# A change to a kernel

A Trainium2 kernel in raw Bass. Each change is traced through the code before it is run; then its result is given, and at the end why.

## The inputs

The reference program's inputs, by name, type and shape:

~~~text
dense_ctx: float32 [512, 16]
ids: int32 [512, 39]
tbl_0: float32 [125000, 16]
tbl_1: float32 [1000, 16]
tbl_2: float32 [1250, 16]
tbl_3: float32 [12500, 16]
tbl_4: float32 [1250, 16]
tbl_5: float32 [1000, 16]
tbl_6: float32 [125000, 16]
tbl_7: float32 [1250, 16]
tbl_8: float32 [1000, 16]
tbl_9: float32 [1000, 16]
tbl_10: float32 [1000, 16]
tbl_11: float32 [12500, 16]
tbl_12: float32 [125000, 16]
tbl_13: float32 [12500, 16]
tbl_14: float32 [1250, 16]
tbl_15: float32 [125000, 16]
tbl_16: float32 [12500, 16]
tbl_17: float32 [1250, 16]
tbl_18: float32 [1250, 16]
tbl_19: float32 [125000, 16]
tbl_20: float32 [1250, 16]
tbl_21: float32 [1250, 16]
tbl_22: float32 [12500, 16]
tbl_23: float32 [1000, 16]
tbl_24: float32 [12500, 16]
tbl_25: float32 [125000, 16]
tbl_26: float32 [1250, 16]
tbl_27: float32 [125000, 16]
tbl_28: float32 [12500, 16]
tbl_29: float32 [125000, 16]
tbl_30: float32 [125000, 16]
tbl_31: float32 [1250, 16]
tbl_32: float32 [1000, 16]
tbl_33: float32 [125000, 16]
tbl_34: float32 [1000, 16]
tbl_35: float32 [125000, 16]
tbl_36: float32 [12500, 16]
tbl_37: float32 [1250, 16]
tbl_38: float32 [12500, 16]
W_top1: float32 [272, 512]
b_top1: float32 [512]
W_top2: float32 [512, 256]
b_top2: float32 [256]
W_top3: float32 [256, 1]
L0_rec_W0: float32 [1521, 128]
L0_rec_W1: float32 [4992, 128]
~~~

## The kernel

This version passes the check below. Parts that the changes do not touch are left out, as marked.

~~~python
from contextlib import ExitStack
import concourse.bass as bass
import concourse.mybir as mybir
import numpy as np
F = 39
D = 16
B = 512
O = 128
P = 128
TILES = B // P
PARTS = 3
R = PARTS * F
PAIRS = F * (F + 1) // 2
PT = 7
REST_T = PT - 1
REST_LO = slice(64, 64 + F)
SELECTS = 3
BASES = ((0, 5, 10, 13, 20), (0, 14, 3, 16, 21), (0, 8, 12, 14, 17))
CHAIN = (1, 3, 0, 2, 4)
LEAD = 2
CH = 512
CB = CH // D
CPT = P // CB
CHUNKS = TILES * CPT
SUBS = CH // P
SB = P // D
GW = F + 1
STEPS = CHUNKS * PT
SPT = CPT * PT
LAG = 5
B_RING = 2
DIRECT = [[1, 3, 5], [], [], []]
WHOLE = 3
Z_LAG = 2
Z_RING = 6
F_RING = 3
RING = LAG + 2
assert RING == PT
LOOK_P = 125
LOOK_CUT = 112
LOOK_MAX = 1250
LOOKS = [19, 19, 8, 8]
LOOK_SPLIT = 9
HALF_B = 5
IDS_GROUP = 4
CUTS = [[19, 34], [26, 33], [22, 31], [22, 31]]
FREE_FIRST = 8
WARM = (6, 4, 4, 2, 2)
PACED_FROM = 40
PACE = (1, 1)
W1_PIECES = 3
COPY_XI = PT - 1 + LAG
TURN_XI = COPY_XI + 2
G_AT = [TURN_XI + 2, TURN_XI + 5]
GPC = len(G_AT)
GS = SUBS // GPC
HB = SB // 2
FILL_A = 4
FILL_B = 3
EMBED_AT = [10, SPT + 2]
SPLIT_AT = [[], [8, 14, 19], [9, 16, 22], [9, 16, 22]]
LINE_AT = [[1, 2, 3], [10, 16, 21], [11, 18, 24], [11, 18, 24]]
X_AT = [[], [21, 22], [23, 24], [23, 24]]
A_AT = [0, 24, 25, 25]
B_AT = [0, 25, 26, 26]
S2_AT = SPT - PT + G_AT[-1] + 1
S2_STEPS = [SPT - 2] * (TILES - 2) + [16]
TOP_AT = [64, 92, 113, 120, 121]
MLP_AT = STEPS + LAG
ZS_AT = [112, 114]
HID1, HID2, DC = 512, 256, 16
H1T, H2T = HID1 // P, HID2 // P
CTX_CHUNK = 6
CTX_AT = 9 * PT
CTX_ROWS = 96
XJ = 2
LAST = MLP_AT + 2 * (H1T + H2T)
def direct(s):
    return s % PT in DIRECT[s // (CPT * PT)]
SPLITS = [sum(not direct(q) for q in range(s)) for s in range(STEPS)]
DIRECT_STEPS = [s for s in range(STEPS) if direct(s)]
def chunk_at(s, offset):
    i, rest = divmod(s - offset, PT)
    return i if rest == 0 and 0 <= i < CHUNKS else None
def build(nc, ids, row_numbers, small_tables, tables, order, dense_t, w0_pair, w0_mirror, w1,
          wt1, bt1, wt2, bt2, wt3, select, ident16, ident32, lines, out):
    f32, bf16, f32r, i32, u8 = mybir.dt.float32, mybir.dt.bfloat16, mybir.dt.float32r, mybir.dt.int32, mybir.dt.uint8
    ACT, ALU = mybir.ActivationFunctionType, mybir.AluOpType
    rows_of = [tables[f].shape[0] for f in order]
    small = sum(n <= LOOK_MAX for n in rows_of)
    blocks_of = [n // LOOK_P for n in rows_of[:small]]
    classes = []
    for n in range(small):
        if classes and blocks_of[n] == blocks_of[classes[-1][0]]:
            classes[-1] = (classes[-1][0], n + 1)
        else:
            classes.append((n, n + 1))
    class_blocks = [blocks_of[lo] for lo, hi in classes]
    assert LOOKS[0] == LOOKS[1] == small and max(LOOKS[2:]) <= min(LOOK_SPLIT, classes[0][1])
    look_banks = [(0, LOOK_SPLIT), (LOOK_SPLIT, small)]
# ... lines 101 to 104 left out
    groups = [list(zip([0] + cuts, cuts + [F])) for cuts in CUTS]
# ... lines 106 to 115 left out
    split_no = {}
    for bt in range(TILES):
# ... lines 118 to 120 left out
    with ctx:
        def sb(name, shape, dt=f32):
            return ctx.enter_context(nc.sbuf_tensor(name, shape, dt))
        def bank(name):
            return ctx.enter_context(nc.psum_tensor(name, [P, 512], f32))
        def sem(name):
            return ctx.enter_context(nc.semaphore(name))
        ids_sb = sb("ids_sb", [P, TILES, F], i32)
        feat = sb("feat", [P, 2, F * D])
        feat_mem = feat[:, :, :].rearrange("p s c -> p (s c)")
        feat_top = feat_mem.bitcast(bf16).rearrange("p (s m d h) -> p s m d h", s=2, d=D, h=2)
        feat_bytes = feat_mem.bitcast(u8).rearrange("p (s c w) -> p s c w", s=2, w=4)
        rest = sb("rest", [P, F * D])
        rest_top = rest[:, :].bitcast(bf16).rearrange("p (m d h) -> p m d h", d=D, h=2)
        parts = sb("parts", [P, D, PARTS, F], bf16)
        ctx_whole = sb("ctx_whole", [CTX_ROWS, 2, B])
        xs = sb("xs", [R, 2, P, D], bf16)
        factors = sb("factors", [P, F_RING, 2, CH])
        sel = sb("sel", [R, SELECTS + 2, P], bf16)
        id16 = sb("id16", [P, P], bf16)
        id32 = sb("id32", [P, P])
        z = sb("z", [P, Z_RING, CH])
        z_hi = sb("z_hi", [P, RING, CH], f32r)
        z_lo = sb("z_lo", [P, RING, CH], f32r)
        w0p = sb("w0p", [P, PT, O])
        w0_hi = sb("w0_hi", [P, PT, O], f32r)
        w0_lo = sb("w0_lo", [P, PT, O], f32r)
        w0_rest = sb("w0_rest", [P, O], f32r)
        xi = sb("xi", [O, CH])
# ... lines 150 to 169 left out
        GATE = [0, 3 * P, B]
# ... lines 171 to 184 left out
        taken = {}
        def lodge(home, size):
            at = taken.get(home, 0)
            taken[home] = at + size
            assert at + size <= homes[home].shape[1]
            return homes[home][:, at:at + size]
        table, table_top, table_bytes = [], [], []
        for (lo, hi), c in zip(classes, class_blocks):
            mem = lodge("g", PARTS * (hi - lo) * c * D)[0:LOOK_P]
            table.append(mem.rearrange("p (k c) -> p k c", k=PARTS))
            table_bytes.append(mem[:, 0:(hi - lo) * c * D].bitcast(u8).rearrange("p (n m w) -> p w n m", w=4, n=hi - lo))
            table_top.append(mem.bitcast(bf16).rearrange("p (k n c d h) -> p k n c d h", k=PARTS, n=hi - lo, d=D, h=2))
        mem = lodge("g", 2 * TILES * F)
        ids_f = mem.rearrange("p (h c) -> p h c", h=2)
        ids_top = mem.bitcast(bf16).rearrange("p (h t f w) -> p h t f w", h=2, t=TILES, w=2)
        look_words = [len(ts) * (hi - lo) * P // 2 for ts, lo, hi in looks]
        ids16 = [lodge(home, words)[0:LOOK_P].bitcast(mybir.dt.int16).rearrange("p (t n b) -> p t n b", t=len(look[0]), b=P)
                 for home, words, look in zip(("g", "factors", "wt1"), look_words, looks)]
        one_hot_mem = [[lodge(home, look_words[k]) for home in names]
                       for k, names in enumerate((("z", "z", "wt2", "z"), ("w1", "w1", "w1", "factors")))]
        for words in look_words[2:]:
            one_hot_mem.append([homes[home][:, at:at + words] for home in ("z", "wt2")
                                for at in range(0, homes[home].shape[1] - words + 1, words)][:look_blocks[2]])
        match_ring = [len(mem) for mem in one_hot_mem]
        one_hot = [[mem[0:LOOK_P].bitcast(bf16).rearrange("p (t n b) -> p t n b", t=len(ts), b=P)
                    for mem in one_hot_mem[k]] for k, (ts, lo, hi) in enumerate(looks)]
        b_bank = [bank(f"b_bank{j}") for j in range(B_RING)]
        l1_bank = [bank(f"l1_bank{j}") for j in range(2)]
        turn_bank = bank("turn_bank")
        g_bank = ctx.enter_context(nc.psum_tensor("g_bank", [P, 2, 512], f32))
        g_banks = [g_bank[:, h, :] for h in range(2)]
        s2_bank = bank("s2_bank")
        turn_banks = [turn_bank[:], g_banks[1], l1_bank[1][:], b_bank[1][:]]
        ids_banks = [turn_bank[:], g_banks[1], g_banks[0], s2_bank[:]]
        looked_banks = [[b[:] for b in b_bank], [b[:] for b in l1_bank], [g_banks[0]], [s2_bank[:]]]
        ids_in = sem("ids_in")
        turner_in = sem("turner_in")
        numbers_in = sem("numbers_in")
        table_in = [sem(f"table_in{k}") for k in range(len(classes))]
        table_split = sem("table_split")
        ids_cast = sem("ids_cast")
        ids_rest = sem("ids_rest")
        ids_turned = sem("ids_turned")
        ids_taken = sem("ids_taken")
        matched = sem("matched")
        looked_up = sem("looked_up")
        embedded = sem("embedded")
        consts_in = sem("consts_in")
        w0_in = sem("w0_in")
        w1_in = sem("w1_in")
        mlp_in = sem("mlp_in")
# ... lines 236 to 242 left out
        rest2 = sem("rest2")
# ... lines 244 to 293 left out
        fill = {job: (k, n) for k, jobs in enumerate(fills) for n, job in enumerate(jobs)}
        def after(sems, *job):
            k, n = fill[job]
            return sems[k], n + 1
        def turn_bank_of(*job):
            return turn_banks[fill[job][0]]
        line_pieces = [sum(len(groups[b]) for b in range(t)) for t in range(TILES + 1)]
        MLP_MM = H1T + H2T + 1
        mlp_bank = [*b_bank, l1_bank[0], s2_bank, *b_bank]
        @block.gpsimd
        def _(pool):
            pool.wait_ge(ids_in, 16)
            sent = 0
            for bt in range(TILES):
                if bt >= 2:
                    pool.wait_ge(*after(turn_filled, "x", bt - 2, XJ - 1))
                    pool.wait_ge(lined, line_pieces[bt - 1])
                for k, (lo, hi) in enumerate(groups[bt]):
                    for n in range(max(lo, LOOKS[bt]), hi):
                        if bt == 0 and sent >= FREE_FIRST:
                            pool.wait_ge(looked_up, sent - FREE_FIRST + 1)
                        if bt and sent >= PACED_FROM:
                            pool.wait_ge(l1_used, (sent - PACED_FROM) * PACE[0] // PACE[1] + 1)
                        nc.gpsimd.indirect_dma_start(
                            feat[:, bt % 2, n * D:(n + 1) * D], None, tables[order[n]],
                            bass.IndirectOffsetOnAxis(ids_sb[:, bt, order[n]:order[n] + 1], 0)
                        ).then_inc(gathered[bt, k], 16)
                        sent += 1
        @block.sync
        def _(sp):
            def bring_table(k):
                for lo, hi in ((0, LOOK_CUT), (LOOK_CUT, LOOK_P)):
                    sp.dma_start(table[k][lo:hi, 0, :], small_tables[k][lo:hi, :]).then_inc(table_in[k], 16)
            sp.dma_start(ids_sb[:], ids).then_inc(ids_in, 16)
            sp.dma_start(id16[:], ident16).then_inc(turner_in, 16)
            sp.dma_start(numbers[:], row_numbers).then_inc(numbers_in, 16)
            bring_table(0)
            for k in range(1, len(classes)):
                bring_table(k)
            sp.dma_start(id32[:], ident32).then_inc(consts_in, 16)
            sp.dma_start(sel[:], select).then_inc(consts_in, 16)
            sp.dma_start(w0p[:], w0_pair.rearrange("t p o -> p t o")).then_inc(w0_in, 16)
            sp.dma_start(w0m, w0_mirror.rearrange("t p o -> p t o")).then_inc(w0_in, 16)
            def spread_lines(bt):
                sp.wait_ge(lined, line_pieces[bt + 1])
                sp.dma_start(lines[bt], line[:, bt % 2, :, :]).then_inc(line_out[bt], 16)
                sp.wait_ge(line_out[bt], 16)
                if bt >= 2:
                    sp.wait_ge(g_summed, CPT * GPC * (bt - 1))
                for b in range(SB):
                    sp.dma_start(diag[b * D:(b + 1) * D, bt % 2, :, b % HB, :],
                                 lines[bt, b::SB].rearrange("r d m -> d r m")).then_inc(diag_in[bt % 2], 16)
            sp.wait_ge(zeroed, 4)
            sp.wait_ge(ones_set, 1)
            for i in range(CHUNKS):
                if i:
                    sp.wait_ge(l1_used, PT * (i - 1) + 1)
                if i % CPT == 0:
                    spread_lines(i // CPT)
                if i == CTX_CHUNK:
                    sp.wait_ge(ctx_zeroed, 1)
                    for lo in range(0, CTX_ROWS, 32):
                        sp.dma_start(ctx_whole[lo:lo + DC, 0, :], dense_t).then_inc(ctx_in, 16)
                        sp.dma_start(ctx_whole[lo:lo + DC, 1, :], wt1[2 * P:2 * P + DC, :]).then_inc(ctx_in, 16)
                if i < W1_PIECES:
                    if i == 0:
                        sp.wait_ge(looked_up, first_match[-1])
                    m = slice(i * F // W1_PIECES, (i + 1) * F // W1_PIECES)
                    sp.dma_start(w1_sb[:, m, :], w1.rearrange("(m n) o -> n m o", n=O)[:, m, :]).then_inc(w1_in, 16)
                if i == W1_PIECES:
                    sp.dma_start(wt1_sb[:], wt1[0:2 * P, :].rearrange("(k p) h -> p k h", p=P)).then_inc(mlp_in, 16)
                    sp.dma_start(wt2_sb[:], wt2.rearrange("(k p) h -> p k h", p=P)).then_inc(mlp_in, 16)
                    sp.dma_start(wt3_sb[:], wt3).then_inc(mlp_in, 16)
                    sp.dma_start(bt1_sb[:], bt1).then_inc(mlp_in, 16)
                    sp.dma_start(bt2_sb[:], bt2).then_inc(mlp_in, 16)
            sp.wait_ge(y_copied, 2)
            sp.dma_start(out.rearrange("b o -> o b"), y_sb[:]).then_inc(y_out, 16)
            sp.wait_ge(y_out, 16)
        @block.scalar
        def _(act):
            def take_x(bt, k, first=0, signal=None):
                end = CB if signal else P
                act.wait_ge(*after(turn_filled, "x", bt, k))
                nc.scalar.activation(
                    xs[:, bt % 2, first:end, k * D // XJ:(k + 1) * D // XJ],
                    turn_bank_of("x", bt, k)[0:R, :].bitcast(bf16).rearrange("p (d b) -> p b d", b=P)[:, first:end, :],
                    ACT.Copy).then_inc(signal or turn_taken[fill["x", bt, k][0]], 1)
            def take_factor(name, i):
                act.wait_ge(*after(turn_filled, name, i, 0))
                if i >= F_RING:
                    act.wait_ge(product, PT * (i - F_RING + 1))
                k = fill[name, i, 0][0]
                nc.scalar.activation(factors[:, i % F_RING, "ab".index(name), :], turn_banks[k],
                                     ACT.Copy).then_inc(turn_taken[k], 1)
            def keep_line(bt, k):
                lo, hi = groups[bt][k]
                if bt >= 2:
                    act.wait_ge(line_out[bt - 2], 16)
                act.wait_ge(rest1, split_no[bt, k] + 1)
                nc.scalar.activation(line[:, bt % 2, :, lo:hi],
                                     feat[:, bt % 2, lo * D:hi * D].rearrange("p (m d) -> p d m", d=D),
                                     ACT.Copy).then_inc(lined, 1)
            def take_ids(job):
                t, j = ids_jobs[job]
                lo, hi = ids_groups[t][j]
                act.wait_ge(ids_turned, job + 1)
                k = next(k for k, look in enumerate(looks) if t in look[0] and look[1] <= lo < look[2])
                nc.scalar.activation(ids16[k][:, looks[k][0].index(t), lo - looks[k][1]:hi - looks[k][1], :],
                                     ids_banks[job % len(ids_banks)][0:LOOK_P, 0:(hi - lo) * P].rearrange(
                                         "p (n b) -> p n b", b=P),
                                     ACT.Copy).then_inc(ids_taken, 1)
            def split_table(k, first, end):
                act.wait_ge(table_in[k], 32)
                nc.scalar.activation(table_top[k][:, 1:PARTS, :, first:end, :, 1].rearrange("p k n c d -> p k n (c d)"),
                                     table_bytes[k][:, 0:2, :, first * D:end * D], ACT.Copy).then_inc(table_split, 1)
            def embed(t):
                if t < 2:
                    act.wait_ge(looked_up, first_match[2])
                    banks = look_banks
                else:
                    act.wait_ge(looked_up, first_match[-1])
                    banks = [(0, LOOKS[t])]
                    act.wait_ge(*after(turn_filled, "x", t - 2, XJ - 1))
                    act.wait_ge(lined, line_pieces[t - 1])
                for bank, (lo, hi) in enumerate(banks):
                    found = looked_banks[t][bank][:, 0:(hi - lo) * PARTS * D].rearrange("p (n k d) -> p n k d", k=PARTS, d=D)
                    nc.scalar.activation(feat_top[:, t % 2, lo:hi, :, 1], found[:, :, 0, :], ACT.Copy)
                    nc.scalar.activation(
                        feat_bytes[:, t % 2, lo * D:hi * D, 0:2].rearrange("p (n d) w -> p n w d", d=D),
                        found[:, :, 1:PARTS, :], ACT.Copy).then_inc(embedded, 1)
            def keep_top(bt, k):
                lo, hi = groups[bt][k]
                if lo < LOOKS[bt]:
                    act.wait_ge(embedded, embeds[bt])
                if hi > LOOKS[bt]:
                    act.wait_ge(gathered[bt, k], 16 * (hi - max(lo, LOOKS[bt])))
                if bt:
                    act.wait_ge(*after(turn_filled, "x", bt - 1, XJ - 1))
                nc.scalar.activation(parts[:, :, 0, lo:hi], feat_top[:, bt % 2, lo:hi, :, 1].rearrange("p m d -> p d m"),
                                     ACT.Copy).then_inc(kept, 1)
            def keep_next(bt, k):
                lo, hi = groups[bt][k]
                act.wait_ge(rest1, split_no[bt, k] + 1)
                nc.scalar.activation(parts[:, :, 1, lo:hi], rest_top[:, lo:hi, :, 1].rearrange("p m d -> p d m"),
                                     ACT.Copy).then_inc(kept, 1)
            act.wait_ge(ids_in, 16)
            nc.scalar.activation(ids_f[:, 0, :], ids_sb[:, :, :].rearrange("p t f -> p (t f)"),
                                 ACT.Copy).then_inc(ids_cast, 1)
            for job in range(ids_done[0]):
                take_ids(job)
            split_table(0, 0, class_blocks[0])
            for job in range(ids_done[0], ids_done[1]):
                take_ids(job)
            split_table(1, 0, HALF_B)
            split_table(1, HALF_B, class_blocks[1])
            for job in range(ids_done[1], len(ids_jobs)):
                take_ids(job)
            def zero_diag(i):
                for h in range(2):
                    r = slice(h * CPT * SUBS // 2, (h + 1) * CPT * SUBS // 2)
                    nc.scalar.activation(diag[:, i, r, :, :].rearrange("p r b m -> p r (b m)"),
                                         z1[:, 0:HB * GW].unsqueeze(1).broadcast_to([P, CPT * SUBS // 2, HB * GW]),
                                         ACT.Copy).then_inc(zeroed, 1)
            act.wait_ge(zero_src, 1)
            zero_diag(0)
            zero_diag(1)
            act.wait_ge(w0_summed, 1)
            nc.scalar.activation(w0_hi[:], w0p[:], ACT.Copy).then_inc(w0_rounded, 1)
            embed(0)
            keep_top(0, 0)
# ... lines 464 to 472 left out
            def round_z(s):
                if direct(s):
                    return
                at = SPLITS[s] % Z_RING
                act.wait_ge(product, s + 1)
                if s >= RING:
                    act.wait_ge(l1_used, s - RING + 1)
                nc.scalar.activation(z_hi[:, s % RING, :], z[:, at, :], ACT.Copy).then_inc(rounded, 1)
            def take_g(j):
                bt, n = divmod(j, CPT * GPC)
                act.wait_ge(g_summed, j + 1)
                if bt >= 2 and n == 0:
                    act.wait_ge(s2_done, bt - 1)
                    act.wait_ge(z_copied, 2 * (bt - 1))
                to = g[:, bt % 2, :, n * GS * SB:(n + 1) * GS * SB]
                nc.scalar.activation(to.rearrange("p m (k q) -> p m k q", k=2),
                                     g_bank[:, :, 0:GS * HB * GW].rearrange("p k (q m) -> p m k q", m=GW),
                                     ACT.Copy).then_inc(g_copied, 1)
            def take_xi(i):
                act.wait_ge(l1_used, PT * (i + 1))
                if i:
                    act.wait_ge(xi_turned, i)
                nc.scalar.activation(xi[:], l1_bank[i % 2][:], ACT.Copy).then_inc(xi_copied, 1)
            def take_xit(i):
                act.wait_ge(xi_turned, i + 1)
                if i >= 2:
                    act.wait_ge(g_summed, GPC * (i - 1))
                nc.scalar.activation(xit[:, i % 2, :], l1_bank[i % 2][:], ACT.Copy).then_inc(xit_copied, 1)
            def relu(m, k):
                lo, hi = GATE[m:m + 2]
                if m == 0 and k == 0:
                    act.wait_ge(mlp_in, 16 * 5)
                    act.wait_ge(s2_done, TILES - 1)
                act.wait_ge(mlp_mm, MLP_MM * m + k + 1)
                h, bias, j = (h1, bt1_sb, k) if k < H1T else (h2, bt2_sb, k - H1T)
                nc.scalar.activation(h[:, j, lo:hi], mlp_bank[k][:, 0:hi - lo], ACT.Relu,
                                     bias=bias[:, j:j + 1]).then_inc(mlp_act, 1)
            for s in range(LAST):
# ... lines 511 to 560 left out
                if s >= MLP_AT and (s - MLP_AT) % 2 == 0 and (s - MLP_AT) // 2 < H1T + H2T:
# ... lines 562 to 565 left out
                    if k < H1T:
                        act.wait_ge(mlp_act, k + 1)
                        nc.scalar.activation(h1_hi[k], h1[:, k, 0:early], ACT.Copy).then_inc(h1_rounded, 1)
            for k in range(H1T + H2T):
                relu(1, k)
        @block.vector
        def _(dve):
            def rest_hi(bt, k):
                lo, hi = groups[bt][k]
                cols = slice(lo * D, hi * D)
                if lo < LOOKS[bt]:
                    dve.wait_ge(embedded, embeds[bt])
                if hi > LOOKS[bt]:
                    dve.wait_ge(gathered[bt, k], 16 * (hi - max(lo, LOOKS[bt])))
                if bt:
                    dve.wait_ge(rest2, split_no[bt - 1, len(groups[bt - 1]) - 1] + 1)
                    dve.wait_ge(kept, 2 * split_no[bt, 0])
                top = feat_top[:, bt % 2, lo:hi, :, 1].rearrange("p m d -> p (m d)")
                nc.vector.tensor_sub(rest[:, cols], feat[:, bt % 2, cols], top).then_inc(rest1, 1)
            def rest_mid(bt, k):
                lo, hi = groups[bt][k]
                dve.wait_ge(rest1, split_no[bt, k] + 1)
                if bt:
                    dve.wait_ge(*after(turn_filled, "x", bt - 1, XJ - 1))
                nc.vector.tensor_sub(parts[:, :, 2, lo:hi],
                                     rest[:, lo * D:hi * D].rearrange("p (m d) -> p d m", d=D),
                                     rest_top[:, lo:hi, :, 1].rearrange("p m d -> p d m")).then_inc(rest2, 1)
            nc.vector.memset(z1[:, 0:SB * GW], 0.0).then_inc(zero_src, 1)
            nc.vector.memset(line[:, :, :, F:GW], 1.0).then_inc(ones_set, 1)
            def match(k, first, end):
                t, lo, hi = looks[k]
                first_number = sum(class_blocks[:look_class[k]])
                for c in range(first, end):
                    if c == 0:
                        dve.wait_ge(ids_taken, ids_done[k])
                    if k == 2 and c == 0:
                        dve.wait_ge(looked_up, first_match[1])
                    if c >= match_ring[k]:
                        dve.wait_ge(looked_up, first_match[k] + c - match_ring[k] + 1)
                    nc.vector.tensor_scalar(one_hot[k][c % match_ring[k]].rearrange("p t n b -> p (t n b)"),
                                            ids16[k].rearrange("p t n b -> p (t n b)"),
                                            numbers[0:LOOK_P, first_number + c:first_number + c + 1], None,
                                            ALU.is_equal).then_inc(matched, 1)
            def split_w0():
                dve.wait_ge(w0_rounded, 1)
                nc.vector.tensor_sub(w0_lo[:], w0p[:], w0_hi[:].bitcast(f32)).then_inc(w0_summed, 1)
                high, low = (numbers[:, k:k + 1] for k in (sum(class_blocks), sum(class_blocks) + 1))
                nc.vector.tensor_scalar(w0_rest[:], w0_hi[:, REST_T, :].bitcast(f32), high, None,
                                        ALU.mult).then_inc(w0_split, 1)
                dve.wait_ge(w0_summed, 2)
                dve.wait_ge(w0_split, 1)
                nc.vector.scalar_tensor_tensor(w0_rest[:], w0_lo[:, REST_T, :].bitcast(f32), low, w0_rest[:].bitcast(f32),
                                               ALU.mult, ALU.add).then_inc(w0_split, 1)
            dve.wait_ge(ids_cast, 1)
            nc.vector.tensor_sub(ids_f[:, 1, :], ids_f[:, 0, :],
                                 ids_top[:, 0, :, :, 1].rearrange("p t f -> p (t f)")).then_inc(ids_rest, 1)
            dve.wait_ge(numbers_in, 16)
            for k in range(2):
                match(k, 0, look_blocks[k])
            dve.wait_ge(w0_in, 32)
            nc.vector.tensor_add(w0p[:], w0p[:], w0m).then_inc(w0_summed, 1)
            if late:
                match(2, 0, look_blocks[2])
            split_w0()
            for k in range(len(groups[0])):
                rest_hi(0, k)
                rest_mid(0, k)
            def take_x(first, end, signal):
                dve.wait_ge(*after(turn_filled, "x", 0, 1))
                nc.vector.tensor_copy(
                    xs[:, 0, first:end, D // XJ:D],
                    turn_bank_of("x", 0, 1)[0:R, :].bitcast(bf16).rearrange("p (d b) -> p b d", b=P)[:, first:end, :]
                ).then_inc(signal, 1)
            take_x(0, CB, chunk0_taken)
            dve.wait_ge(*after(turn_filled, "b", 0, 0))
            nc.vector.tensor_copy(factors[:, 0, 1, :], b_bank[1][:]).then_inc(turn_taken[3], 1)
            def multiply(s):
                i, u = divmod(s, PT)
# ... lines 644 to 659 left out
                else:
                    dve.wait_ge(selected, SELECTS * i + j + 1)
                    other = b_bank[(SELECTS * i + j) % B_RING][:]
                nc.vector.tensor_tensor(target, one, other, ALU.mult).then_inc(product, 1)
            def rest_z(s):
                if direct(s):
                    return
                dve.wait_ge(rounded, SPLITS[s] + 1)
                if s >= RING:
                    dve.wait_ge(l1_used, s - RING + 1)
                low, rows = (z_lo, slice(0, P)) if s % PT != REST_T else (z_hi, REST_LO)
                nc.vector.tensor_sub(low[rows, s % RING, :], z[rows, SPLITS[s] % Z_RING, :],
                                     z_hi[rows, s % RING, :].bitcast(f32)).then_inc(remainder, 1)
            def copy_pooled(bt):
                dve.wait_ge(g_copied, CPT * GPC * (bt + 1))
                if bt == 0:
                    dve.wait_ge(zeroed, 4)
                nc.vector.tensor_copy(z1[:, bt * P:(bt + 1) * P], g[:, bt % 2, F, :]).then_inc(z_copied, 1)
            def copy_z(bt):
                dve.wait_ge(s2_done, bt + 1)
                nc.vector.tensor_copy(z2[:, bt * P:(bt + 1) * P], s2_bank[:, 0:P]).then_inc(z_copied, 1)
            for s in range(LAST):
# ... lines 682 to 688 left out
                if s == CTX_CHUNK * PT:
                    nc.vector.memset(ctx_whole[:], 0.0).then_inc(ctx_zeroed, 1)
                if s == CTX_AT + 1:
                    dve.wait_ge(ctx_rounded, 2)
# ... lines 693 to 703 left out
                for j, at in enumerate(TOP_AT[1:3]):
                    if s == at:
                        dve.wait_ge(top_rounded, 1)
                        if j:
                            dve.wait_ge(l1_used, STEPS - PT + 3)
                        nc.vector.tensor_sub(wt1_lo[j], wt1_sb[:, j, :], wt1_hi[:, j, :].bitcast(f32)).then_inc(top_split, 1)
                if s == TOP_AT[4]:
                    dve.wait_ge(top_rounded, 2)
                    dve.wait_ge(l1_used, STEPS - PT + 5)
                    nc.vector.tensor_sub(wt2_lo, wt2_sb[:], wt2_hi.bitcast(f32)).then_inc(top_split, 1)
                for j, (at, part) in enumerate(zip(ZS_AT, (z1, z2))):
                    if s == at:
                        dve.wait_ge(zs_rounded, j + 1)
                        nc.vector.tensor_sub(zs_lo[j], part[:, 0:early], zs_hi[j].bitcast(f32)).then_inc(zs_split, 1)
                if s >= MLP_AT and (s - MLP_AT) % 2 == 0 and (s - MLP_AT) // 2 < H1T:
                    k = (s - MLP_AT) // 2
                    dve.wait_ge(h1_rounded, k + 1)
                    nc.vector.tensor_sub(h1_lo[k], h1[:, k, 0:early], h1_hi[k].bitcast(f32)).then_inc(h1_split, 1)
                tile, k = divmod(s - S2_AT, SPT)
                if 0 <= tile < TILES - 1 and k == 1:
# ... lines 724 to 728 left out
            for m in range(2):
                lo, hi = GATE[m:m + 2]
                dve.wait_ge(mlp_mm, MLP_MM * (m + 1))
                nc.vector.tensor_copy(y_sb[:, lo:hi], l1_bank[1][0:1, lo:hi]).then_inc(y_copied, 1)
        @block.tensor
        def _(pe):
            def turn_ids(job):
                t, j = ids_jobs[job]
                lo, hi = ids_groups[t][j]
                if job >= len(ids_banks):
                    pe.wait_ge(ids_taken, job - len(ids_banks) + 1)
                for n in range(lo, hi):
                    for h in range(2):
                        last = nc.tensor.matmul(ids_banks[job % len(ids_banks)][0:LOOK_P, (n - lo) * P:(n - lo + 1) * P],
                                                ids_top[:, h, t, order[n]:order[n] + 1, 1].broadcast_to([P, LOOK_P]),
                                                id16[:], start=h == 0, stop=h == 1)
                last.then_inc(ids_turned, 1)
            def look_up(k, first, end):
                ts, lo, hi = looks[k]
                for c in range(first, end):
                    pe.wait_ge(matched, first_match[k] + c + 1)
                    for j, t in enumerate(ts):
                        banks = look_banks if t < 2 else [(0, LOOKS[t])]
                        for n in range(lo, hi):
                            bank = next(x for x, b in enumerate(banks) if b[0] <= n < b[1])
                            at = (n - banks[bank][0]) * PARTS * D
                            last = nc.tensor.matmul(looked_banks[t][bank][:, at:at + PARTS * D],
                                                    one_hot[k][c % match_ring[k]][:, j, n - lo, :],
                                                    table_top[look_class[k]][:, :, n - lo, c, :, 1],
                                                    start=(t, bank) not in opened,
                                                    stop=c == look_blocks[k] - 1 and n == banks[bank][1] - 1)
                            opened.add((t, bank))
                    last.then_inc(looked_up, 1)
            def turn_free(*job):
                k, n = fill[job]
                if n:
                    pe.wait_ge(turn_taken[k], n)
            def turn_x(bt, k):
                turn_free("x", bt, k)
                if k == 0:
                    pe.wait_ge(rest2, split_no[bt, len(groups[bt]) - 1] + 1)
                    pe.wait_ge(kept, 2 * (split_no[bt, len(groups[bt]) - 1] + 1))
                bank16 = turn_bank_of("x", bt, k).bitcast(bf16)
                for j in range(D // XJ):
                    last = nc.tensor.transpose(bank16[0:R, j * P:(j + 1) * P],
                                               parts[:, k * D // XJ + j, :, :].rearrange("p k m -> p (k m)"),
                                               id16[:])
                last.then_inc(turn_filled[fill["x", bt, k][0]], 1)
            def features_there(i):
                bt, c = divmod(i, CPT)
                if i == 0:
                    pe.wait_ge(chunk0_taken, XJ)
                elif c == 0 or i == 1:
                    for k in range(XJ):
                        pe.wait_ge(*after(turn_taken, "x", bt, k))
            def columns(bt, c):
                return xs[:, bt % 2, c * CB:(c + 1) * CB, :].rearrange("p b d -> p (b d)")
            def fill_factor(name, i):
                turn_free(name, i, 0)
                features_there(i)
                k = fill[name, i, 0][0]
                nc.tensor.matmul(turn_banks[k], sel[:, SELECTS + "ab".index(name), :], columns(i // CPT, i % CPT),
                                 start=True, stop=True).then_inc(turn_filled[k], 1)
            def select(i, j):
                q = SELECTS * i + j
                if j == 0:
                    features_there(i)
                if q >= B_RING:
                    before, number = divmod(q - B_RING, SELECTS)
                    pe.wait_ge(product, PT * before + 2 * number + 2)
                elif q == 1:
                    pe.wait_ge(*after(turn_taken, "b", 0, 0))
                nc.tensor.matmul(b_bank[q % B_RING][:], sel[:, j, :], columns(*divmod(i, CPT)),
                                 start=True, stop=True).then_inc(selected, 1)
            def layer1(s):
                i, u = divmod(s, PT)
                bank, t = l1_bank[i % 2], s % RING
                if s == 0:
                    pe.wait_ge(w0_split, 2)
                if direct(s):
                    pe.wait_ge(product, s + 1)
                else:
                    pe.wait_ge(remainder, SPLITS[s] + 1)
                if u == 0 and i >= 2:
                    pe.wait_ge(xit_copied, i - 1)
                if direct(s):
                    nc.tensor.matmul(bank[:], w0p[:, t, :], direct_z[:, (s - SPLITS[s]) % WHOLE, :],
                                     start=u == 0, stop=False).then_inc(l1_used, 1)
                elif u == REST_T:
                    nc.tensor.matmul(bank[:], w0_rest[:], z_hi[:, t, :], start=False, stop=True).then_inc(l1_used, 1)
                else:
                    nc.tensor.matmul(bank[:], w0_hi[:, t, :], z_hi[:, t, :], start=u == 0, stop=False)
                    nc.tensor.matmul(bank[:], w0_hi[:, t, :], z_lo[:, t, :], start=False, stop=False)
                    nc.tensor.matmul(bank[:], w0_lo[:, t, :], z_hi[:, t, :],
                                     start=False, stop=False).then_inc(l1_used, 1)
            def turn_xi(i):
                pe.wait_ge(xi_copied, i + 1)
                for r in range(SUBS):
                    last = nc.tensor.transpose(l1_bank[i % 2][:, r * P:(r + 1) * P], xi[:, r * P:(r + 1) * P], id32[:])
                last.then_inc(xi_turned, 1)
# ... lines 829 to 849 left out
            def layer2(bt, first, end):
# ... lines 851 to 862 left out
                if end == F:
                    last.then_inc(s2_done, 1)
            def split_mlp1(k):
                o = mlp_bank[k][:, 0:early]
                h = slice(k * P, (k + 1) * P)
                nc.tensor.matmul(o, wt1c_sb[:, h], dt_sb[:, 0:early], start=True, stop=False)
                for j in range(2):
                    nc.tensor.matmul(o, wt1_hi[:, j, h], zs_hi[j], start=False, stop=False)
                    nc.tensor.matmul(o, wt1_hi[:, j, h], zs_lo[j], start=False, stop=False)
                    last = nc.tensor.matmul(o, wt1_lo[j][:, h], zs_hi[j], start=False, stop=j == 1)
                last.then_inc(mlp_mm, 1)
            def split_mlp2(k):
                o = mlp_bank[H1T + k][:, 0:early]
                h = slice(k * P, (k + 1) * P)
                for kk in range(H1T):
                    if k == 0:
                        if kk == 0:
                            pe.wait_ge(top_split, 3)
                        pe.wait_ge(h1_split, kk + 1)
                    nc.tensor.matmul(o, wt2_hi[:, kk, h], h1_hi[kk], start=kk == 0, stop=False)
                    nc.tensor.matmul(o, wt2_hi[:, kk, h], h1_lo[kk], start=False, stop=False)
                    last = nc.tensor.matmul(o, wt2_lo[:, kk, h], h1_hi[kk], start=False, stop=kk == H1T - 1)
                last.then_inc(mlp_mm, 1)
            def mlp1(m, k, first=True, second=True):
                lo, hi = GATE[m:m + 2]
                o = mlp_bank[k][:, 0:hi - lo]
                h = slice(k * P, (k + 1) * P)
                if first:
                    if m:
                        pe.wait_ge(mlp_act, (H1T + H2T))
                    nc.tensor.matmul(o, wt1c_sb[:, h], dt_sb[:, lo:hi], start=True, stop=False)
                    nc.tensor.matmul(o, wt1_sb[:, 0, h], z1[:, lo:hi], start=False, stop=False)
                if second:
                    nc.tensor.matmul(o, wt1_sb[:, 1, h], z2[:, lo:hi], start=False, stop=True).then_inc(mlp_mm, 1)
            def mlp2(m, k):
                lo, hi = GATE[m:m + 2]
                for kk in range(H1T):
                    if k == 0:
                        pe.wait_ge(mlp_act, (H1T + H2T) * m + kk + 1)
                    last = nc.tensor.matmul(mlp_bank[H1T + k][:, 0:hi - lo], wt2_sb[:, kk, k * P:(k + 1) * P],
                                            h1[:, kk, lo:hi], start=kk == 0, stop=kk == H1T - 1)
                last.then_inc(mlp_mm, 1)
            def mlp3(m):
                lo, hi = GATE[m:m + 2]
                if m:
                    pe.wait_ge(y_copied, 1)
                for k in range(H2T):
                    pe.wait_ge(mlp_act, (H1T + H2T) * m + H1T + k + 1)
                    last = nc.tensor.matmul(l1_bank[1][0:1, lo:hi], wt3_sb[:, k:k + 1], h2[:, k, lo:hi],
                                            start=k == 0, stop=k == H2T - 1)
                last.then_inc(mlp_mm, 1)
            def keep_warm(n, bank):
                for _ in range(n):
                    nc.tensor.matmul(bank[:], sel[:, 0, :], sel[:, 0:4, :].rearrange("p q c -> p (q c)"),
                                     start=True, stop=True)
            opened = set()
            pe.wait_ge(turner_in, 16)
            pe.wait_ge(ids_rest, 1)
            for job in range(8):
                turn_ids(job)
            pe.wait_ge(table_split, 1)
            look_up(0, 0, 2)
            for job in range(8, ids_done[1]):
                turn_ids(job)
            look_up(0, 2, look_blocks[0])
            middle = (ids_done[1] + len(ids_jobs) + 1) // 2
            for job in range(ids_done[1], middle):
                turn_ids(job)
            pe.wait_ge(table_split, 2)
            look_up(1, 0, 3)
            for job in range(middle, len(ids_jobs)):
                turn_ids(job)
            look_up(1, 3, HALF_B)
            pe.wait_ge(table_split, 3)
            look_up(1, HALF_B, look_blocks[1])
            pe.wait_ge(ids_taken, len(ids_jobs))
            if late:
                look_up(2, 0, look_blocks[2])
            pe.wait_ge(consts_in, 32)
            pe.wait_ge(embedded, embeds[0])
            keep_warm(WARM[0], b_bank[0])
            for k in range(len(groups[0]) - 1):
                pe.wait_ge(rest2, split_no[0, k] + 1)
                keep_warm(WARM[1 + k], b_bank[0])
            for k in range(XJ):
                turn_x(0, k)
            keep_warm(WARM[3], b_bank[0])
            pe.wait_ge(embedded, embeds[1])
            fill_factor("a", 0)
            fill_factor("b", 0)
            select(0, 0)
            for s in range(LAST):
                bt, v = divmod(s, SPT)
                i, u = divmod(s + LEAD, PT)
                if i < CHUNKS and u in (0, 2, 4):
                    select(i, u // 2)
# ... lines 959 to 966 left out
                        g_block(GPC * i + r)
                tile, k = divmod(s - S2_AT, SPT)
                if 0 <= tile < TILES - 1 and k < S2_STEPS[tile]:
                    layer2(tile, F * k // S2_STEPS[tile], F * (k + 1) // S2_STEPS[tile])
                if (i := chunk_at(s, FILL_B)) is not None and (i + 1) % CPT:
                    fill_factor("b", i + 1)
                if (i := chunk_at(s, FILL_A)) is not None and (i + 1) % CPT:
                    fill_factor("a", i + 1)
                if s < LAG:
                    keep_warm(WARM[4], l1_bank[0])
                if LAG <= s < STEPS + LAG:
                    layer1(s - LAG)
                if bt + 1 < TILES and v == A_AT[bt + 1]:
                    fill_factor("a", CPT * (bt + 1))
                if bt + 1 < TILES and v == B_AT[bt + 1]:
                    fill_factor("b", CPT * (bt + 1))
                if s >= MLP_AT and (s - MLP_AT) % 2 == 0 and (s - MLP_AT) // 2 < H1T + H2T:
                    k = (s - MLP_AT) // 2
                    if k == 0:
# ... lines 986 to 1034 left out
def _batches():
    return np.arange(B).reshape(-1, GS, 2, HB).transpose(0, 2, 1, 3).reshape(-1)
def _selections(factors):
    s = np.zeros((R, SELECTS + 2, P), np.float32)
    for q in range(SELECTS + 2):
        for p in range(P):
            if factors[q, p] >= 0:
                s[factors[q, p]::F, q, p] = 1.0
    return s
def kernel(**inputs):
# ... lines 1045 to 1049 left out
    order = sorted(range(F), key=lambda f: rows[f])
# ... lines 1051 to 1058 left out
            w0_mirror[t, p] = w0[m * F + n]
    small = [n for n in sorted(rows) if n <= LOOK_MAX]
    assert all(n % LOOK_P == 0 for n in small)
    blocks = sorted({n // LOOK_P for n in small})
    row_numbers = np.zeros((P, sum(blocks) + 2), np.float32)
    row_numbers[0:LOOK_P, 0:sum(blocks)] = np.concatenate(
        [np.arange(LOOK_P * c).reshape(LOOK_P, c) for c in blocks], axis=1)
    row_numbers[:, sum(blocks)], row_numbers[:, sum(blocks) + 1] = ~second, second
    arrays = {
        "ids": np.ascontiguousarray(a["ids"].reshape(TILES, P, F).transpose(1, 0, 2)),
        "dense_t": np.ascontiguousarray(a["dense_ctx"][_batches()].T),
        "w0_pair": w0_pair,
        "w0_mirror": w0_mirror,
        "w1": a["L0_rec_W1"],
        "wt1": a["W_top1"],
        "bt1": np.ascontiguousarray(a["b_top1"].reshape(H1T, P).T),
        "wt2": a["W_top2"],
        "bt2": np.ascontiguousarray(a["b_top2"].reshape(H2T, P).T),
        "wt3": np.ascontiguousarray(a["W_top3"].reshape(H2T, P).T),
        "row_numbers": row_numbers,
        "select": _selections(factors).astype(ml_dtypes.bfloat16),
        "ident16": np.eye(P, dtype=ml_dtypes.bfloat16),
        "ident32": np.eye(P, dtype=np.float32),
    }
    for k, c in enumerate(blocks):
        arrays[f"small_{k}"] = np.concatenate([a[f"tbl_{f}"].reshape(LOOK_P, c * D) for f in order
                                               if rows[f] == LOOK_P * c], axis=1)
    arrays.update({f"tbl_{f}": a[f"tbl_{f}"] for f in range(F)})
    nc = bacc.Bacc("TRN2", target_bir_lowering=False, num_devices=1)
    aps = {k: nc.dram_tensor(k, v.shape, mybir.dt.from_np(v.dtype), kind="ExternalInput").ap()
           for k, v in arrays.items()}
    tables = [aps.pop(f"tbl_{f}") for f in range(F)]
    small_tables = [aps.pop(f"small_{k}") for k in range(len(blocks))]
    lines = nc.dram_tensor("lines", (TILES, P, D, GW), mybir.dt.float32, kind="Internal").ap()
    out = nc.dram_tensor("y", (B, 1), mybir.dt.float32, kind="ExternalOutput").ap()
# ... lines 1094 to 1097 left out
~~~

## The check

Each version is built for the chip and then run in the instruction-level simulator with its race detector on. The run must end, and the outputs must be finite and agree with the reference within bounds. A version can fail by a data race, a semaphore race, a deadlock, NaN or inf, wrong values, a read of memory that it has not written, or a refusal by the build. The simulator fills memory that was never written with NaN and refuses most reads of bytes that still belong to an earlier tile.

## Change 1, to the kernel above

~~~diff
--- before.py
+++ after.py
@@ -45,9 +45,10 @@
 IDS_GROUP = 4
 CUTS = [[19, 34], [26, 33], [22, 31], [22, 31]]
 FREE_FIRST = 8
-WARM = (6, 4, 4, 2, 2)
-PACED_FROM = 40
-PACE = (1, 1)
+WARM = (6, 3, 2)
+BETWEEN, BETWEEN_FROM = 2, 13
+PACED_FROM = 26
+PACE = (7, 8)
 W1_PIECES = 3
 COPY_XI = PT - 1 + LAG
 TURN_XI = COPY_XI + 2
@@ -83,11 +84,13 @@
     i, rest = divmod(s - offset, PT)
     return i if rest == 0 and 0 <= i < CHUNKS else None
 def build(nc, ids, row_numbers, small_tables, tables, order, dense_t, w0_pair, w0_mirror, w1,
-          wt1, bt1, wt2, bt2, wt3, select, ident16, ident32, lines, out):
-    f32, bf16, f32r, i32, u8 = mybir.dt.float32, mybir.dt.bfloat16, mybir.dt.float32r, mybir.dt.int32, mybir.dt.uint8
+          wt1, bt1, wt2, bt2, wt3, select, ident_half, ident16, ident32, lines, out):
+    f32, bf16, f16, f32r, i32, u8 = (mybir.dt.float32, mybir.dt.bfloat16, mybir.dt.float16, mybir.dt.float32r,
+                                     mybir.dt.int32, mybir.dt.uint8)
     ACT, ALU = mybir.ActivationFunctionType, mybir.AluOpType
     rows_of = [tables[f].shape[0] for f in order]
     small = sum(n <= LOOK_MAX for n in rows_of)
+    assert LOOK_MAX <= 2048
     blocks_of = [n // LOOK_P for n in rows_of[:small]]
     classes = []
     for n in range(small):
@@ -137,6 +140,7 @@
         xs = sb("xs", [R, 2, P, D], bf16)
         factors = sb("factors", [P, F_RING, 2, CH])
         sel = sb("sel", [R, SELECTS + 2, P], bf16)
+        id_half = sb("id_half", [P, P], f16)
         id16 = sb("id16", [P, P], bf16)
         id32 = sb("id32", [P, P])
         z = sb("z", [P, Z_RING, CH])
@@ -194,9 +198,7 @@
             table.append(mem.rearrange("p (k c) -> p k c", k=PARTS))
             table_bytes.append(mem[:, 0:(hi - lo) * c * D].bitcast(u8).rearrange("p (n m w) -> p w n m", w=4, n=hi - lo))
             table_top.append(mem.bitcast(bf16).rearrange("p (k n c d h) -> p k n c d h", k=PARTS, n=hi - lo, d=D, h=2))
-        mem = lodge("g", 2 * TILES * F)
-        ids_f = mem.rearrange("p (h c) -> p h c", h=2)
-        ids_top = mem.bitcast(bf16).rearrange("p (h t f w) -> p h t f w", h=2, t=TILES, w=2)
+        ids_half = lodge("g", TILES * (small + 1) // 2).bitcast(f16)[:, 0:TILES * small].rearrange("p (t f) -> p t f", t=TILES)
         look_words = [len(ts) * (hi - lo) * P // 2 for ts, lo, hi in looks]
         ids16 = [lodge(home, words)[0:LOOK_P].bitcast(mybir.dt.int16).rearrange("p (t n b) -> p t n b", t=len(look[0]), b=P)
                  for home, words, look in zip(("g", "factors", "wt1"), look_words, looks)]
@@ -223,7 +225,6 @@
         table_in = [sem(f"table_in{k}") for k in range(len(classes))]
         table_split = sem("table_split")
         ids_cast = sem("ids_cast")
-        ids_rest = sem("ids_rest")
         ids_turned = sem("ids_turned")
         ids_taken = sem("ids_taken")
         matched = sem("matched")
@@ -312,11 +313,13 @@
                     for n in range(max(lo, LOOKS[bt]), hi):
                         if bt == 0 and sent >= FREE_FIRST:
                             pool.wait_ge(looked_up, sent - FREE_FIRST + 1)
+                        if bt and sent < PACED_FROM:
+                            pool.wait_ge(looked_up, BETWEEN * (sent - BETWEEN_FROM))
                         if bt and sent >= PACED_FROM:
                             pool.wait_ge(l1_used, (sent - PACED_FROM) * PACE[0] // PACE[1] + 1)
                         nc.gpsimd.indirect_dma_start(
                             feat[:, bt % 2, n * D:(n + 1) * D], None, tables[order[n]],
-                            bass.IndirectOffsetOnAxis(ids_sb[:, bt, order[n]:order[n] + 1], 0)
+                            bass.IndirectOffsetOnAxis(ids_sb[:, bt, n:n + 1], 0)
                         ).then_inc(gathered[bt, k], 16)
                         sent += 1
         @block.sync
@@ -325,11 +328,12 @@
                 for lo, hi in ((0, LOOK_CUT), (LOOK_CUT, LOOK_P)):
                     sp.dma_start(table[k][lo:hi, 0, :], small_tables[k][lo:hi, :]).then_inc(table_in[k], 16)
             sp.dma_start(ids_sb[:], ids).then_inc(ids_in, 16)
-            sp.dma_start(id16[:], ident16).then_inc(turner_in, 16)
+            sp.dma_start(id_half[:], ident_half).then_inc(turner_in, 16)
             sp.dma_start(numbers[:], row_numbers).then_inc(numbers_in, 16)
             bring_table(0)
             for k in range(1, len(classes)):
                 bring_table(k)
+            sp.dma_start(id16[:], ident16).then_inc(consts_in, 16)
             sp.dma_start(id32[:], ident32).then_inc(consts_in, 16)
             sp.dma_start(sel[:], select).then_inc(consts_in, 16)
             sp.dma_start(w0p[:], w0_pair.rearrange("t p o -> p t o")).then_inc(w0_in, 16)
@@ -437,8 +441,7 @@
                 nc.scalar.activation(parts[:, :, 1, lo:hi], rest_top[:, lo:hi, :, 1].rearrange("p m d -> p d m"),
                                      ACT.Copy).then_inc(kept, 1)
             act.wait_ge(ids_in, 16)
-            nc.scalar.activation(ids_f[:, 0, :], ids_sb[:, :, :].rearrange("p t f -> p (t f)"),
-                                 ACT.Copy).then_inc(ids_cast, 1)
+            nc.scalar.activation(ids_half, ids_sb[:, :, 0:small], ACT.Copy).then_inc(ids_cast, 1)
             for job in range(ids_done[0]):
                 take_ids(job)
             split_table(0, 0, class_blocks[0])
@@ -616,9 +619,6 @@
                 dve.wait_ge(w0_split, 1)
                 nc.vector.scalar_tensor_tensor(w0_rest[:], w0_lo[:, REST_T, :].bitcast(f32), low, w0_rest[:].bitcast(f32),
                                                ALU.mult, ALU.add).then_inc(w0_split, 1)
-            dve.wait_ge(ids_cast, 1)
-            nc.vector.tensor_sub(ids_f[:, 1, :], ids_f[:, 0, :],
-                                 ids_top[:, 0, :, :, 1].rearrange("p t f -> p (t f)")).then_inc(ids_rest, 1)
             dve.wait_ge(numbers_in, 16)
             for k in range(2):
                 match(k, 0, look_blocks[k])
@@ -738,10 +738,9 @@
                 if job >= len(ids_banks):
                     pe.wait_ge(ids_taken, job - len(ids_banks) + 1)
                 for n in range(lo, hi):
-                    for h in range(2):
-                        last = nc.tensor.matmul(ids_banks[job % len(ids_banks)][0:LOOK_P, (n - lo) * P:(n - lo + 1) * P],
-                                                ids_top[:, h, t, order[n]:order[n] + 1, 1].broadcast_to([P, LOOK_P]),
-                                                id16[:], start=h == 0, stop=h == 1)
+                    last = nc.tensor.matmul(ids_banks[job % len(ids_banks)][0:LOOK_P, (n - lo) * P:(n - lo + 1) * P],
+                                            ids_half[:, t, n:n + 1].broadcast_to([P, LOOK_P]), id_half[:],
+                                            start=True, stop=True)
                 last.then_inc(ids_turned, 1)
             def look_up(k, first, end):
                 ts, lo, hi = looks[k]
@@ -917,7 +916,7 @@
                                      start=True, stop=True)
             opened = set()
             pe.wait_ge(turner_in, 16)
-            pe.wait_ge(ids_rest, 1)
+            pe.wait_ge(ids_cast, 1)
             for job in range(8):
                 turn_ids(job)
             pe.wait_ge(table_split, 1)
@@ -941,12 +940,10 @@
             pe.wait_ge(consts_in, 32)
             pe.wait_ge(embedded, embeds[0])
             keep_warm(WARM[0], b_bank[0])
-            for k in range(len(groups[0]) - 1):
-                pe.wait_ge(rest2, split_no[0, k] + 1)
-                keep_warm(WARM[1 + k], b_bank[0])
+            pe.wait_ge(rest2, split_no[0, len(groups[0]) - 2] + 1)
+            keep_warm(WARM[1], b_bank[0])
             for k in range(XJ):
                 turn_x(0, k)
-            keep_warm(WARM[3], b_bank[0])
             pe.wait_ge(embedded, embeds[1])
             fill_factor("a", 0)
             fill_factor("b", 0)
@@ -973,7 +970,7 @@
                 if (i := chunk_at(s, FILL_A)) is not None and (i + 1) % CPT:
                     fill_factor("a", i + 1)
                 if s < LAG:
-                    keep_warm(WARM[4], l1_bank[0])
+                    keep_warm(WARM[2], l1_bank[0])
                 if LAG <= s < STEPS + LAG:
                     layer1(s - LAG)
                 if bt + 1 < TILES and v == A_AT[bt + 1]:
@@ -1065,7 +1062,7 @@
         [np.arange(LOOK_P * c).reshape(LOOK_P, c) for c in blocks], axis=1)
     row_numbers[:, sum(blocks)], row_numbers[:, sum(blocks) + 1] = ~second, second
     arrays = {
-        "ids": np.ascontiguousarray(a["ids"].reshape(TILES, P, F).transpose(1, 0, 2)),
+        "ids": np.ascontiguousarray(a["ids"][:, order].reshape(TILES, P, F).transpose(1, 0, 2)),
         "dense_t": np.ascontiguousarray(a["dense_ctx"][_batches()].T),
         "w0_pair": w0_pair,
         "w0_mirror": w0_mirror,
@@ -1077,6 +1074,7 @@
         "wt3": np.ascontiguousarray(a["W_top3"].reshape(H2T, P).T),
         "row_numbers": row_numbers,
         "select": _selections(factors).astype(ml_dtypes.bfloat16),
+        "ident_half": np.eye(P, dtype=np.float16),
         "ident16": np.eye(P, dtype=ml_dtypes.bfloat16),
         "ident32": np.eye(P, dtype=np.float32),
     }
~~~

### Trace

1. Hunks in order.
- Constants: WARM shrinks to three entries, BETWEEN=2 and BETWEEN_FROM=13 are new, PACED_FROM goes 40→26, PACE becomes 7/8.
- `build` signature: adds `ident_half`, `f16` and an assert on LOOK_MAX.
- SBUF: new `id_half` [128,128] f16. `ids_f`/`ids_top` in home "g" are replaced by `ids_half`.
- Semaphore `ids_rest` removed.
- Pool: new `looked_up` wait; the index column becomes `n`.
- SP: `id_half` now signals `turner_in`; the `id16` DMA moves later and signals `consts_in`.
- ACT: one cast of `ids_sb[:, :, 0:small]` into `ids_half`.
- DVE: the id subtraction is gone.
- PE: `turn_ids` uses one matmul per feature, the start wait is on `ids_cast`, and warm-up waits and matmuls are trimmed.
- Host: ids columns permuted by `order`; `ident_half` array added.

2. Space and shape of `ids_half`. The assert `LOOKS[0] == LOOKS[1] == small` gives small = 19. The lodge takes 4*20//2 = 40 words, or 80 halves; the view uses 0:76, split as 4 by 19. Input `ids_sb[:, :, 0:small]` is [128,4,19], so the shapes match. The old lodge was 2*4*39 = 312 words, so "g" needs less. `id_half` adds 256 bytes per partition, which is small.

3. Are fp16 ids exact? Small tables have at most 1250 rows, so ids stay below 1250, and fp16 holds integers up to 2048. Each output of `turn_ids` is a sum with a single nonzero product (the identity), accumulated in fp32. The value is exact, and `start=True, stop=True` per column range suits disjoint, non-accumulating outputs. Both operands are fp16 in SBUF and the output is fp32 in PSUM. This closes.

4. Do the columns agree? The host writes `a["ids"][:, order]`, so column n holds feature order[n]. Pool gathers `tables[order[n]]` with `ids_sb[:, bt, n:n + 1]`, and `turn_ids` reads `ids_half[:, t, n:n + 1]`. The two printed readers are both converted. The `ident_half` argument reaches `build` through lines left out; `aps` contains it by name.

5. Who orders `ids_half` and `id_half`? ACT waits `ids_in` 16, casts, and increments `ids_cast`. PE waits `turner_in` 16 (the single `id_half` DMA) and `ids_cast` 1. Both are full counts. Removing the DVE subtraction removes its `ids_cast` wait, but DVE's first match still waits `ids_taken`, which follows ids_turned and so the cast. `ids_rest` has no printed user left. This closes.

6. Pool waits. Tile 0 sends n = 19..38, so sent = 0..19. Tile 1 is sent 20..39. For sent 20 the wait is looked_up 2*7 = 14; for sent 25 it is 2*12 = 24. Does looked_up reach 24? Look 0 and look 1 cover classes 0 and 1, and look 2 takes class 0 again; the total is 2*b0 + b1. The inputs list gives small tables of 1000 and 1250 rows, so b0 = 8 and b1 = 10. With b1 at 10 at most (1250/125), b0 = 7 or more is needed. `looks` is left out, so this remains a small uncertainty. None of the printed lookups waits for tile 1's gathers, so there is no cycle.

7. Paced waits. sent 26 needs l1_used 1; sent 39 needs 13*7//8+1 = 12, reached by layer1 at s = 16. Group 2 of tile 1 is split at 19 by SPLIT_AT, so it is in time. Tile 2 group 0 ends at sent 53: 27*7//8+1 = 24, s = 28, split at 28+9 = 37. Tile 2's last is sent 70: 44*7//8+1 = 39, s = 43, split at 50. Tile 3's last is sent 101: 75*7//8+1 = 66, s = 70, split at 56+22 = 78. Tile 3 group 0 ends at sent 84: 51, s = 55, split at 65. No cycle.

8. Warm-up changes. PE formerly waited rest2 for groups 0 and 1 in turn; now it waits for group 1 only, and the count is monotone. `turn_x(0, 0)` still waits for the last group's rest2 and kept. `keep_warm(WARM[0], b_bank[0])` still follows `embedded`, embeds[0]. The WARM indexes 0, 1, 2 fit three entries. This closes.

9. `consts_in`. SP now issues three DMAs on it:
`sp.dma_start(id16[:], ident16).then_inc(consts_in, 16)`, then `id32`, then `sel`. The sum is 48, where the kernel above had two DMAs and a sum of 32. The only printed wait is the unchanged context line `pe.wait_ge(consts_in, 32)`. Is 32 enough for all three? Any two complete DMAs give 32: id16+id32, id16+sel, or id32+sel. The Trainium skill's DMA page says one DMA's increment arrives piecewise from up to 16 engines and that completion is not FIFO per issuing engine. So, taken by itself, 32 can even be a mixture of partial increments, none of which proves a particular transfer has landed.

10. Does another wait cover the gap? The next PE instructions are `embedded` and then `keep_warm`, which reads `sel[:, 0, :]` and `sel[:, 0:4, :]`; `turn_x` soon reads `id16[:]`. `embedded` depends on lookups, hence on tables, numbers and ids, and, through ACT's wait on `w0_summed`, on w0; all these DMAs use other semaphores. `rest2` goes back to gathers and embeds. `w0_split` depends on w0, not sel, and PE waits for it only in layer1. No printed line brings the third increment to PE. Even if DMAs on SP's queue were taken as finishing in issue order, 32 would cover id16 and id32 but not `sel`, the last issued.

11. How would it show? By time PE reaches the line, long after the lookups, all 48 have likely arrived, so values would come out right and there would be neither NaN nor hang. The fault lies in ordering: the third DMA's increment is unordered against the wait at 32. A read of `sel` that this wait does not cover is the consequence, one instruction later.

12. Weighing. Casting, permutation, pacing and warm-up close, apart from the left-out `looks` in step 6. The `consts_in` mismatch is present on every schedule. The wait is met before the read of `sel`, so a semaphore race is forecast first, with a data race on `sel` as the alternative reading.

Verdict before the run: it fails with a semaphore race (chance of passing: 5 in 100).

### Result

The version failed with a semaphore race.

~~~text
SemaphoreRace: The program ends on core 0 but no engine of the core is ordered after these semaphore increments. Wait for each on core 0 before the program ends (a plain Pool drain also waits for Pool's own DMAs):
  semaphore $112 consts_in: SP (I-468) (incremented it to 48)
~~~

## Trying a fix

Step 9 found it: three DMAs now signal `consts_in`, while PE still waits for 32. The message's increment to 48, issued by SP as I-468, is the one that this wait leaves out, and no engine is ordered after it. PE's wait has to ask for 48 before `keep_warm` reads `sel`.

~~~diff
--- before.py
+++ after.py
@@ -938,5 +938,5 @@
             if late:
                 look_up(2, 0, look_blocks[2])
-            pe.wait_ge(consts_in, 32)
+            pe.wait_ge(consts_in, 48)
             pe.wait_ge(embedded, embeds[0])
             keep_warm(WARM[0], b_bank[0])
~~~

Three DMAs of 16 make 48, so the wait now covers `id16`, `id32` and `sel` before PE reads any of them, and the last increment has an engine behind it. None of the three waits on PE, so no cycle arises. The remaining risks are the Pool waits on `looked_up`, whose highest count of 24 rests on `looks`, which is left out, and a second fault at the end of the program. Both look small. Chance of passing: 88 in 100.

The patched version passed the check.

The run confirms the patch: no race is reported and the program ends with right values; the patched version was not run on a chip. It cures the fault and adds no order beyond the three constants' DMAs. It gives up nothing of the change: `id16`, `id32` and `sel` all keep `consts_in`. No other printed wait on `consts_in` needs mending.

## Why change 1 failed

The deciding rule, that a DMA's increment must have an engine of the core ordered after it before the program ends, comes from the message. Before the change the count was full: `id16` signalled `turner_in`, only `id32` and `sel` used `consts_in`, and 32 was the sum of their two increments.

On a chip, too, the wait at 32 alone does not cover all three DMAs. The Trainium skill's DMA page says that completion is not FIFO per issuing engine, and that DMAs sharing a semaphore can fill a count with early engine completions. What `keep_warm` makes of `sel` is overwritten and not used; `turn_x` reads `id16`, and `fill_factor` and `select` read `sel`, with no wait on `consts_in` that covers all three DMAs, though behind `w0_in`, whose DMAs SP issues later and whose full count PE follows through `matched`. Not run.

The trace in hindsight. The forecast was right. Step 9 decided it, and step 10 tied it to the reads of `sel` and `id16`. Recounted, the sums of steps 2, 7 and 9 hold. Step 6 rested on the left-out `looks`. Step 11's remark that all 48 "have likely arrived" was a guess about timing, and its "one instruction later" is not exact: as step 10 says, the wait on `embedded` stands between the wait at 32 and the read of `sel`. The message names an increment that no engine is ordered after, not the mixed counts of step 9. The patched version settles, for the checker, step 6's doubt about `looked_up` reaching 24 and the pacing of step 7. It shows no second fault.

To carry over. When a change moves a DMA onto a semaphore that others share, add up all its increments again and look at every wait on it, including waits that the diff leaves untouched. A wait that guards the data of DMAs whose completions nothing else orders must ask for the sum of all that can have arrived by then, and some engine must be ordered after the last increment before the program ends.
